# A change to a kernel

A Trainium2 kernel in Tile. Each change is traced through the code before it is run; then its result is given, and at the end why.

## The inputs

The reference program's inputs, by name, type and shape:

~~~text
x: float32 [32, 512, 512]
adj: int32 [512, 512]
L0_gnn_W: float32 [512, 256]
L0_gnn_a: float32 [2, 256, 1]
L1_gnn_Wq: float32 [512, 512]
L1_gnn_bq: float32 [512]
L1_gnn_Wk: float32 [512, 512]
L1_gnn_bk: float32 [512]
L1_gnn_Wv: float32 [512, 512]
L1_gnn_bv: float32 [512]
L1_gnn_Wo: float32 [512, 512]
L1_gnn_bo: float32 [512]
~~~

## The kernel

This version passes the check below.

~~~python
import math
from contextlib import ExitStack
import concourse.bass as bass
import concourse.tile as tile
from concourse import mybir
from concourse.masks import make_identity
from concourse._compat import with_exitstack
F32 = mybir.dt.float32
AF = mybir.ActivationFunctionType
ALU = mybir.AluOpType
P = 128
EPS = 1e-5
ALPHA = 0.2
NEG = -1000000000.0
MASKED = -1e30
MIN_INIT = 3e38
@with_exitstack
def kernel_body(
    ctx: ExitStack,
    tc: tile.TileContext,
    x: bass.AP,
    xt: bass.AP,
    adj: bass.AP,
    w: bass.AP,
    wt: bass.AP,
    a: bass.AP,
    wqt: bass.AP,
    wkt: bass.AP,
    wvt: bass.AP,
    wot: bass.AP,
    bq: bass.AP,
    bk: bass.AP,
    bv: bass.AP,
    bo: bass.AP,
    out: bass.AP,
):
    nc = tc.nc
    B, N, F = x.shape
    F1 = w.shape[1]
    H = 8
    D = F // H
    NB = N // P
    FC = F // P
    OC = F1 // P
    NP = H // 2
    SCALE = 1.0 / math.sqrt(D)
    assert math.frexp(SCALE)[0] == 0.5 and D == 64
    const = ctx.enter_context(tc.tile_pool(name="const", bufs=1))
    io = ctx.enter_context(tc.tile_pool(name="io", bufs=1))
    act = ctx.enter_context(tc.tile_pool(name="act", bufs=1))
    prob = ctx.enter_context(tc.tile_pool(name="prob", bufs=2))
    small = ctx.enter_context(tc.tile_pool(name="small", bufs=4))
    ps_s = ctx.enter_context(tc.tile_pool(name="ps_s", bufs=3, space=bass.MemoryType.PSUM))
    ps_t = ctx.enter_context(tc.tile_pool(name="ps_t", bufs=2, space=bass.MemoryType.PSUM))
    ps_m = ctx.enter_context(tc.tile_pool(name="ps_m", bufs=3, space=bass.MemoryType.PSUM))
    ident = const.tile([P, P], F32, name="ident")
    make_identity(nc, ident)
    eps = const.tile([P, 1], F32, name="eps")
    nc.gpsimd.memset(eps, EPS)
    w_sb = const.tile([P, FC, F1 + 1], F32, name="w_sb")
    wn_sb = const.tile([P, FC, P], F32, name="wn_sb")
    mask0 = const.tile([P, NB, N], F32, name="mask0")
    mask1 = const.tile([P, NB, N], F32, name="mask1")
    wq_sb = const.tile([P, FC, F], F32, name="wq_sb")
    wk_sb = const.tile([P, FC, F], F32, name="wk_sb")
    wv_sb = const.tile([P, FC, F], F32, name="wv_sb")
    wo_sb = const.tile([P, FC, F], F32, name="wo_sb")
    bq_sb = const.tile([P, FC], F32, name="bq_sb")
    bk_sb = const.tile([P, FC], F32, name="bk_sb")
    bv_sb = const.tile([P, F], F32, name="bv_sb")
    bo_sb = const.tile([P, F], F32, name="bo_sb")
    def load_x(b):
        xt_sb = io.tile([P, FC, N], F32, name=f"xt_{b}", tag="xt")
        nc.sync.dma_start(xt_sb, xt[b].rearrange("(c p) n -> p c n", p=P))
        x_sb = io.tile([P, NB, F], F32, name=f"x_{b}", tag="x")
        nc.sync.dma_start(x_sb, x[b].rearrange("(c p) f -> p c f", p=P))
        return xt_sb, x_sb
    nc.sync.dma_start(w_sb[:, :, :F1], w.rearrange("(c p) o -> p c o", p=P))
    loaded = {0: load_x(0)}
    wt_sb = prob.tile([P, OC, F], F32, name="wt_sb", tag="e", bufs=1)
    nc.scalar.dma_start(wt_sb, wt.rearrange("(c p) f -> p c f", p=P))
    a_sb = const.tile([P, OC, 2], F32, name="a_sb")
    nc.scalar.dma_start(a_sb, a)
    adj_sb = act.tile([P, NB, N], adj.dtype, name="adj_sb", tag="x1t")
    nc.scalar.dma_start(adj_sb, adj.rearrange("(c p) n -> p c n", p=P))
    for c in range(NB):
        nc.vector.tensor_scalar(
            mask0[:, c, :], adj_sb[:, c, :], -1.0, -NEG, ALU.add, ALU.mult
        )
        nc.vector.tensor_scalar(
            mask1[:, c, :], adj_sb[:, c, :], 0.0, MASKED, ALU.is_equal, ALU.mult
        )
    for dst, src in ((wq_sb, wqt), (wk_sb, wkt), (wv_sb, wvt), (wo_sb, wot)):
        nc.scalar.dma_start(dst, src.rearrange("(c p) d -> p c d", p=P))
    nc.gpsimd.dma_start(bq_sb, bq)
    nc.gpsimd.dma_start(bk_sb, bk)
    nc.gpsimd.dma_start(bv_sb, bv.partition_broadcast(P))
    nc.gpsimd.dma_start(bo_sb, bo.partition_broadcast(P))
    pa = ps_m.tile([P, FC, 2], F32, name="pa", tag="m")
    for c in range(FC):
        for o in range(OC):
            nc.tensor.matmul(
                pa[:, c, :],
                wt_sb[:, o, c * P : (c + 1) * P],
                a_sb[:, o, :],
                start=(o == 0),
                stop=(o == OC - 1),
            )
    nc.vector.tensor_copy(w_sb[:, :, F1 : F1 + 1], pa[:, :, 0:1])
    for c in range(FC):
        nc.vector.tensor_copy(wn_sb[:, c, :], pa[:, c, 1:2].to_broadcast([P, P]))
    def matmul_f(ps, lhs, rhs):
        for c in range(FC):
            nc.tensor.matmul(ps, lhs(c), rhs(c), start=(c == 0), stop=(c == FC - 1))
    def layernorm(z, name):
        stats = small.tile([P, NB, 6], F32, name=f"stats_{name}", tag="stats")
        mv = small.tile([P, NB, 2], F32, name=f"mv_{name}", tag="mv")
        for i in range(NB):
            nc.vector.bn_stats(stats[:, i, :], z[:, i, :])
            nc.vector.bn_aggr(mv[:, i, :], stats[:, i, :])
        rstd = small.tile([P, NB], F32, name=f"rstd_{name}", tag="rstd")
        nc.scalar.activation(rstd, mv[:, :, 1], AF.Sqrt, bias=eps)
        nc.vector.reciprocal(rstd, rstd)
        for i in range(NB):
            nc.vector.tensor_scalar(
                z[:, i, :],
                z[:, i, :],
                mv[:, i, 0:1],
                rstd[:, i : i + 1],
                ALU.subtract,
                ALU.mult,
            )
    def exp_rows(p, scores, mask, total, name):
        least = small.tile([P, 1], F32, name=f"least_{name}", tag="least")
        nc.vector.tensor_tensor_reduce(
            out=p,
            in0=scores,
            in1=mask,
            scale=-1.0,
            scalar=MIN_INIT,
            op0=ALU.add,
            op1=ALU.min,
            accum_out=least,
        )
        nc.scalar.activation(p, p, AF.Exp, bias=least, scale=-1.0, accum_out=total)
    def transpose_rows(dst, src, c, name, engine):
        pt = ps_t.tile([P, NB * P], F32, name=f"pt_{name}", tag="t")
        for i in range(NB):
            nc.tensor.transpose(
                pt[:, i * P : (i + 1) * P], src[:, i, c * P : (c + 1) * P], ident
            )
        if engine == "act":
            nc.scalar.copy(dst, pt)
        else:
            nc.vector.tensor_copy(dst, pt)
    st = {}
    def layer0_scores(b):
        xt_sb, x_sb = loaded[b]
        h_sb = act.tile([P, NB, F1 + 1], F32, name=f"h_{b}", tag="h")
        z = act.tile([P, NB, F], F32, name=f"x1_{b}", tag="x1")
        for i in range(NB):
            ph = ps_m.tile([P, F1 + 1], F32, name=f"ph_{b}_{i}", tag="m")
            matmul_f(
                ph, lambda c: xt_sb[:, c, i * P : (i + 1) * P], lambda c: w_sb[:, c, :]
            )
            nc.scalar.copy(h_sb[:, i, :], ph)
            nc.gpsimd.tensor_tensor(
                z[:, i, F1:], x_sb[:, i, F1:], h_sb[:, i, :F1], ALU.add
            )
        pn = ps_m.tile([P, N], F32, name=f"pn_{b}", tag="m")
        matmul_f(pn, lambda c: wn_sb[:, c, :], lambda c: xt_sb[:, c, :])
        e = prob.tile([P, NB, N], F32, name=f"e_{b}", tag="e", bufs=1)
        total = small.tile([P, NB], F32, name=f"tot0_{b}", tag="total", bufs=6)
        for i in range(NB):
            ei = e[:, i, :]
            nc.scalar.activation(ei, pn, AF.Identity, bias=h_sb[:, i, F1 : F1 + 1])
            nc.vector.scalar_tensor_tensor(ei, ei, ALPHA, ei, ALU.mult, ALU.max)
        for i in range(NB):
            exp_rows(e[:, i, :], e[:, i, :], mask0[:, i, :], total[:, i : i + 1], f"0_{b}_{i}")
        nc.vector.reciprocal(total, total)
        st["l0", b] = h_sb, z, e, total
    def layer0_values(b):
        x_sb = loaded.pop(b)[1]
        h_sb, z, e, total = st.pop(("l0", b))
        et = prob.tile([P, NB, N], F32, name=f"et_{b}", tag="pt")
        for j in range(NB):
            transpose_rows(et[:, j, :], e, j, f"e_{b}_{j}", "act" if j % 2 else "dve")
        for i in range(NB):
            po = ps_m.tile([P, F1], F32, name=f"po_{b}_{i}", tag="m")
            for j in range(NB):
                nc.tensor.matmul(
                    po,
                    et[:, j, i * P : (i + 1) * P],
                    h_sb[:, j, :F1],
                    start=(j == 0),
                    stop=(j == NB - 1),
                )
            nc.vector.scalar_tensor_tensor(
                z[:, i, :F1], po, total[:, i : i + 1], x_sb[:, i, :F1], ALU.mult, ALU.add
            )
        layernorm(z, f"0_{b}")
        if b + 1 < B:
            loaded[b + 1] = load_x(b + 1)
        res = act.tile([P, NB, F], F32, name=f"res_{b}", tag="res", bufs=2)
        for i in range(NB):
            nc.gpsimd.tensor_tensor(res[:, i, :], z[:, i, :], bo_sb, ALU.add)
        st["x1", b] = z
        st["res", b] = res
    def transpose_x1(b):
        z = st.pop(("x1", b))
        x1t = act.tile([P, FC, N], F32, name=f"x1t_{b}", tag="x1t")
        for c in range(FC):
            transpose_rows(x1t[:, c, :], z, c, f"x1_{b}_{c}", "act" if c % 2 else "dve")
        st["x1t", b] = x1t
    def project_qk(b, hp):
        x1t = st["x1t", b]
        cols = slice(hp * P, (hp + 1) * P)
        for what, w_t, bias in (("q", wq_sb, bq_sb), ("k", wk_sb, bk_sb)):
            ps = ps_m.tile([P, N], F32, name=f"p{what}_{b}_{hp}", tag="m")
            matmul_f(ps, lambda c: w_t[:, c, cols], lambda c: x1t[:, c, :])
            t = act.tile([P, N], F32, name=f"{what}_{b}_{hp}", tag=what, bufs=3)
            if what == "q":
                nc.vector.tensor_scalar(
                    t, ps, bias[:, hp : hp + 1], SCALE, ALU.add, ALU.mult
                )
            else:
                nc.scalar.activation(t, ps, AF.Identity, bias=bias[:, hp : hp + 1])
            st[what, b, hp] = t
    def project_v(b):
        x1t = st["x1t", b]
        v = act.tile([P, NB, F], F32, name=f"v_{b}", tag="v", bufs=2)
        for i in range(NB):
            ps = ps_m.tile([P, F], F32, name=f"pv_{b}_{i}", tag="m")
            matmul_f(
                ps, lambda c: x1t[:, c, i * P : (i + 1) * P], lambda c: wv_sb[:, c, :]
            )
            nc.vector.tensor_tensor(v[:, i, :], ps, bv_sb, ALU.add)
        st["v", b] = v
    def head_scores(b, hp):
        q, k = st.pop(("q", b, hp)), st.pop(("k", b, hp))
        heads = []
        for j in range(2):
            p = prob.tile([P, NB, N], F32, name=f"p_{b}_{hp}_{j}", tag="p", bufs=4)
            total = small.tile([P, NB], F32, name=f"tot_{b}_{hp}_{j}", tag="total", bufs=6)
            heads.append((p, total))
        for i in range(NB):
            for j, (p, total) in enumerate(heads):
                rows = slice(j * D, (j + 1) * D)
                ps = ps_s.tile([P, N], F32, name=f"ps_{b}_{hp}_{i}_{j}", tag="s")
                nc.tensor.matmul(
                    ps, q[rows, i * P : (i + 1) * P], k[rows, :], start=True, stop=True
                )
                exp_rows(
                    p[:, i, :], ps, mask1[:, i, :], total[:, i : i + 1], f"{b}_{hp}_{i}_{j}"
                )
        for p, total in heads:
            nc.vector.reciprocal(total, total)
            for i in range(NB):
                nc.vector.tensor_scalar(
                    p[:, i, :], p[:, i, :], total[:, i : i + 1], None, ALU.mult
                )
        st["p", b, hp] = [p for p, _ in heads]
    def head_values(b, hp):
        v = st["v", b]
        if hp == 0:
            st["ot", b] = act.tile([P, NP, N], F32, name=f"ot_{b}", tag="ot")
        pts = []
        for j, p in enumerate(st.pop(("p", b, hp))):
            pt = prob.tile([P, NB, N], F32, name=f"pt_{b}_{hp}_{j}", tag="pt")
            for c in range(NB):
                transpose_rows(
                    pt[:, c, :], p, c, f"p_{b}_{hp}_{j}_{c}", "act" if c % 2 else "dve"
                )
            pts.append(pt)
        po = ps_m.tile([P, N], F32, name=f"pav_{b}_{hp}", tag="m")
        for j, pt in enumerate(pts):
            head = 2 * hp + j
            for c in range(NB):
                nc.tensor.matmul(
                    po[j * D : (j + 1) * D, :],
                    v[:, c, head * D : (head + 1) * D],
                    pt[:, c, :],
                    start=(c == 0),
                    stop=(c == NB - 1),
                )
        nc.scalar.copy(st["ot", b][:, hp, :], po)
    def finish(b):
        ot, res = st.pop(("ot", b)), st.pop(("res", b))
        for i in range(NB):
            ps = ps_m.tile([P, F], F32, name=f"pf_{b}_{i}", tag="m")
            matmul_f(
                ps, lambda c: ot[:, c, i * P : (i + 1) * P], lambda c: wo_sb[:, c, :]
            )
            nc.vector.tensor_tensor(res[:, i, :], ps, res[:, i, :], ALU.add)
        layernorm(res, f"1_{b}")
        nc.sync.dma_start(out[b].rearrange("(c p) f -> p c f", p=P), res)
    layer0_scores(0)
    layer0_values(0)
    transpose_x1(0)
    project_v(0)
    project_qk(0, 0)
    before = None
    for b in range(B):
        more = b + 1 < B
        for hp in range(NP):
            head_scores(b, hp)
            if hp + 1 < NP:
                project_qk(b, hp + 1)
            if before is not None:
                head_values(*before)
            before = (b, hp)
            if hp == 0 and b > 0:
                finish(b - 1)
            if more:
                if hp == 0:
                    layer0_scores(b + 1)
                elif hp == 1:
                    layer0_values(b + 1)
                elif hp == 2:
                    transpose_x1(b + 1)
                else:
                    project_v(b + 1)
                    project_qk(b + 1, 0)
    head_values(*before)
    finish(B - 1)
def kernel(
    x,
    adj,
    L0_gnn_W,
    L0_gnn_a,
    L1_gnn_Wq,
    L1_gnn_bq,
    L1_gnn_Wk,
    L1_gnn_bk,
    L1_gnn_Wv,
    L1_gnn_bv,
    L1_gnn_Wo,
    L1_gnn_bo,
):
    import numpy as np
    import concourse.bacc as bacc
    from concourse.bass_utils import run_bass_kernel_spmd
    x, adj, W, a, Wq, bq, Wk, bk, Wv, bv, Wo, bo = (
        np.asarray(v)
        for v in (
            x, adj, L0_gnn_W, L0_gnn_a, L1_gnn_Wq, L1_gnn_bq, L1_gnn_Wk, L1_gnn_bk,
            L1_gnn_Wv, L1_gnn_bv, L1_gnn_Wo, L1_gnn_bo,
        )
    )
    laid_out = {
        "x": x,
        "xt": x.transpose(0, 2, 1),
        "adj": adj,
        "w": W,
        "wt": W.T,
        "a": a.reshape(2, -1, P).transpose(2, 1, 0),
        "wqt": Wq.T,
        "wkt": Wk.T,
        "wvt": Wv.T,
        "wot": Wo.T,
        "bq": bq.reshape(-1, P).T,
        "bk": bk.reshape(-1, P).T,
        "bv": bv,
        "bo": bo,
    }
    nc = bacc.Bacc("TRN2", target_bir_lowering=False, num_devices=1)
    arrays, args = {}, []
    for name, v in laid_out.items():
        v = np.ascontiguousarray(v)
        arrays[f"in_{name}_dram"] = v
        args.append(
            nc.dram_tensor(
                f"in_{name}_dram", v.shape, mybir.dt.from_np(v.dtype), kind="ExternalInput"
            ).ap()
        )
    args.append(nc.dram_tensor("out_0_dram", x.shape, F32, kind="ExternalOutput").ap())
    with tile.TileContext(nc) as tc:
        kernel_body(tc, *args)
    r = run_bass_kernel_spmd(nc, [arrays], core_ids=[0])
    return r.results[0]["out_0_dram"]
~~~

## The check

Each version is built for the chip and then run in the instruction-level simulator with its race detector on. The run must end, and the outputs must be finite and agree with the reference within bounds. A version can fail by a data race, a semaphore race, a deadlock, NaN or inf, wrong values, a read of memory that it has not written, or a refusal by the build. The simulator fills memory that was never written with NaN and refuses most reads of bytes that still belong to an earlier tile. Tile gives a tile its slot at its first write; tiles of one tag take their slots in the order in which the code first writes them, while other ready work may be reordered; a deadlock over slots is found when the kernel is built.

## Change 1, to the kernel above

~~~diff
--- before.py
+++ after.py
@@ -6,9 +6,11 @@
 from concourse.masks import make_identity
 from concourse._compat import with_exitstack
 F32 = mybir.dt.float32
+BF16 = mybir.dt.bfloat16
 AF = mybir.ActivationFunctionType
 ALU = mybir.AluOpType
 P = 128
+G = 32
 EPS = 1e-5
 ALPHA = 0.2
 NEG = -1000000000.0
@@ -35,6 +37,9 @@
     out: bass.AP,
 ):
     nc = tc.nc
+    def _prelu(out, in_, bias):
+        nc.scalar.activation(out, in_, AF.Identity, bias=bias)
+        nc.vector.scalar_tensor_tensor(out, out, ALPHA, out, ALU.mult, ALU.max)
     B, N, F = x.shape
     F1 = w.shape[1]
     H = 8
@@ -50,52 +55,74 @@
     act = ctx.enter_context(tc.tile_pool(name="act", bufs=1))
     prob = ctx.enter_context(tc.tile_pool(name="prob", bufs=2))
     small = ctx.enter_context(tc.tile_pool(name="small", bufs=4))
-    ps_s = ctx.enter_context(tc.tile_pool(name="ps_s", bufs=3, space=bass.MemoryType.PSUM))
-    ps_t = ctx.enter_context(tc.tile_pool(name="ps_t", bufs=2, space=bass.MemoryType.PSUM))
-    ps_m = ctx.enter_context(tc.tile_pool(name="ps_m", bufs=3, space=bass.MemoryType.PSUM))
+    dram = ctx.enter_context(tc.tile_pool(name="dram", bufs=2, space=bass.MemoryType.DRAM))
+    ps_s = ctx.enter_context(tc.tile_pool(name="ps_s", bufs=4, space=bass.MemoryType.PSUM))
+    ps_m = ctx.enter_context(tc.tile_pool(name="ps_m", bufs=4, space=bass.MemoryType.PSUM))
+    ctx.enter_context(tc.manual_schedule(engines={mybir.EngineType.PE}))
     ident = const.tile([P, P], F32, name="ident")
     make_identity(nc, ident)
     eps = const.tile([P, 1], F32, name="eps")
     nc.gpsimd.memset(eps, EPS)
-    w_sb = const.tile([P, FC, F1 + 1], F32, name="w_sb")
-    wn_sb = const.tile([P, FC, P], F32, name="wn_sb")
-    mask0 = const.tile([P, NB, N], F32, name="mask0")
-    mask1 = const.tile([P, NB, N], F32, name="mask1")
+    w_sb = const.tile([P, FC, 2 + F1], F32, name="w_sb")
+    mask0 = const.tile([P, NB, N], BF16, name="mask0")
+    mask0t = const.tile([P, NB, N], BF16, name="mask0t")
+    mask1 = const.tile([P, NB, N], BF16, name="mask1")
     wq_sb = const.tile([P, FC, F], F32, name="wq_sb")
     wk_sb = const.tile([P, FC, F], F32, name="wk_sb")
     wv_sb = const.tile([P, FC, F], F32, name="wv_sb")
     wo_sb = const.tile([P, FC, F], F32, name="wo_sb")
     bq_sb = const.tile([P, FC], F32, name="bq_sb")
+    bqs_sb = const.tile([P, FC], F32, name="bqs_sb")
     bk_sb = const.tile([P, FC], F32, name="bk_sb")
-    bv_sb = const.tile([P, F], F32, name="bv_sb")
+    bv_sb = const.tile([P, FC], F32, name="bv_sb")
     bo_sb = const.tile([P, F], F32, name="bo_sb")
-    def load_x(b):
+    st = {}
+    def load_xt(b):
         xt_sb = io.tile([P, FC, N], F32, name=f"xt_{b}", tag="xt")
         nc.sync.dma_start(xt_sb, xt[b].rearrange("(c p) n -> p c n", p=P))
-        x_sb = io.tile([P, NB, F], F32, name=f"x_{b}", tag="x")
+        st["xt", b] = xt_sb
+    def load_x(b):
+        x_sb = io.tile([P, NB, F], F32, name=f"x_{b}", tag="x", bufs=3)
         nc.sync.dma_start(x_sb, x[b].rearrange("(c p) f -> p c f", p=P))
-        return xt_sb, x_sb
-    nc.sync.dma_start(w_sb[:, :, :F1], w.rearrange("(c p) o -> p c o", p=P))
-    loaded = {0: load_x(0)}
-    wt_sb = prob.tile([P, OC, F], F32, name="wt_sb", tag="e", bufs=1)
+        st["x1", b] = x_sb
+    nc.sync.dma_start(w_sb[:, :, 2:], w.rearrange("(c p) o -> p c o", p=P))
+    load_xt(0)
+    load_x(0)
+    wt_sb = prob.tile([P, OC, F], F32, name="wt_sb", tag="pt", bufs=1)
     nc.scalar.dma_start(wt_sb, wt.rearrange("(c p) f -> p c f", p=P))
     a_sb = const.tile([P, OC, 2], F32, name="a_sb")
     nc.scalar.dma_start(a_sb, a)
-    adj_sb = act.tile([P, NB, N], adj.dtype, name="adj_sb", tag="x1t")
+    adj_sb = prob.tile([P, NB, N], adj.dtype, name="adj_sb", tag="t", bufs=2)
     nc.scalar.dma_start(adj_sb, adj.rearrange("(c p) n -> p c n", p=P))
+    adjp_sb = prob.tile([P, NB, N], adj.dtype, name="adjp_sb", tag="t", bufs=2)
+    for g in range(4):
+        nc.scalar.dma_start(
+            adjp_sb[g * G : (g + 1) * G],
+            adj[g * P : (g + 1) * P].rearrange("(i q) n -> q i n", q=G),
+        )
+    maskf = prob.tile([P, NB, N], F32, name="maskf", tag="et", bufs=1)
     for c in range(NB):
         nc.vector.tensor_scalar(
-            mask0[:, c, :], adj_sb[:, c, :], -1.0, -NEG, ALU.add, ALU.mult
-        )
+            maskf[:, c, :], adj_sb[:, c, :], -1.0, -NEG, ALU.add, ALU.mult
+        )
+        nc.vector.tensor_copy(mask0[:, c, :], maskf[:, c, :])
+    for c in range(NB):
         nc.vector.tensor_scalar(
-            mask1[:, c, :], adj_sb[:, c, :], 0.0, MASKED, ALU.is_equal, ALU.mult
-        )
-    for dst, src in ((wq_sb, wqt), (wk_sb, wkt), (wv_sb, wvt), (wo_sb, wot)):
+            mask1[:, c, :].rearrange("p (g i q) -> p i g q", g=4, i=NB),
+            adjp_sb[:, c, :].rearrange("p (i g q) -> p i g q", g=4, i=NB),
+            0.0,
+            MASKED,
+            ALU.is_equal,
+            ALU.mult,
+        )
+    for dst, src in ((wv_sb, wvt), (wq_sb, wqt), (wk_sb, wkt), (wo_sb, wot)):
         nc.scalar.dma_start(dst, src.rearrange("(c p) d -> p c d", p=P))
     nc.gpsimd.dma_start(bq_sb, bq)
     nc.gpsimd.dma_start(bk_sb, bk)
-    nc.gpsimd.dma_start(bv_sb, bv.partition_broadcast(P))
+    with nc.allow_non_contiguous_dma(reason="512 numbers, once"):
+        nc.gpsimd.dma_start(bv_sb, bv.rearrange("(c p) -> p c", p=P))
     nc.gpsimd.dma_start(bo_sb, bo.partition_broadcast(P))
+    nc.vector.tensor_scalar(bqs_sb, bq_sb, SCALE, None, ALU.mult)
     pa = ps_m.tile([P, FC, 2], F32, name="pa", tag="m")
     for c in range(FC):
         for o in range(OC):
@@ -106,12 +133,19 @@
                 start=(o == 0),
                 stop=(o == OC - 1),
             )
-    nc.vector.tensor_copy(w_sb[:, :, F1 : F1 + 1], pa[:, :, 0:1])
-    for c in range(FC):
-        nc.vector.tensor_copy(wn_sb[:, c, :], pa[:, c, 1:2].to_broadcast([P, P]))
+    nc.vector.tensor_copy(w_sb[:, :, :2], pa)
+    for j in range(NB):
+        pm = ps_m.tile([P, N], F32, name=f"pm_{j}", tag="m")
+        for i in range(NB):
+            nc.tensor.transpose(
+                pm[:, i * P : (i + 1) * P], maskf[:, i, j * P : (j + 1) * P], ident
+            )
+        nc.scalar.copy(mask0t[:, j, :], pm)
     def matmul_f(ps, lhs, rhs):
         for c in range(FC):
             nc.tensor.matmul(ps, lhs(c), rhs(c), start=(c == 0), stop=(c == FC - 1))
+    def psum(name):
+        return ps_m.tile([P, N], F32, name=name, tag="m")
     def layernorm(z, name):
         stats = small.tile([P, NB, 6], F32, name=f"stats_{name}", tag="stats")
         mv = small.tile([P, NB, 2], F32, name=f"mv_{name}", tag="mv")
@@ -130,10 +164,9 @@
                 ALU.subtract,
                 ALU.mult,
             )
-    def exp_rows(p, scores, mask, total, name):
-        least = small.tile([P, 1], F32, name=f"least_{name}", tag="least")
+    def minus_max(out, scores, mask, least):
         nc.vector.tensor_tensor_reduce(
-            out=p,
+            out=out,
             in0=scores,
             in1=mask,
             scale=-1.0,
@@ -142,187 +175,259 @@
             op1=ALU.min,
             accum_out=least,
         )
-        nc.scalar.activation(p, p, AF.Exp, bias=least, scale=-1.0, accum_out=total)
-    def transpose_rows(dst, src, c, name, engine):
-        pt = ps_t.tile([P, NB * P], F32, name=f"pt_{name}", tag="t")
-        for i in range(NB):
-            nc.tensor.transpose(
-                pt[:, i * P : (i + 1) * P], src[:, i, c * P : (c + 1) * P], ident
-            )
-        if engine == "act":
-            nc.scalar.copy(dst, pt)
-        else:
-            nc.vector.tensor_copy(dst, pt)
-    st = {}
-    def layer0_scores(b):
-        xt_sb, x_sb = loaded[b]
-        h_sb = act.tile([P, NB, F1 + 1], F32, name=f"h_{b}", tag="h")
-        z = act.tile([P, NB, F], F32, name=f"x1_{b}", tag="x1")
-        for i in range(NB):
-            ph = ps_m.tile([P, F1 + 1], F32, name=f"ph_{b}_{i}", tag="m")
-            matmul_f(
-                ph, lambda c: xt_sb[:, c, i * P : (i + 1) * P], lambda c: w_sb[:, c, :]
-            )
-            nc.scalar.copy(h_sb[:, i, :], ph)
-            nc.gpsimd.tensor_tensor(
-                z[:, i, F1:], x_sb[:, i, F1:], h_sb[:, i, :F1], ALU.add
-            )
-        pn = ps_m.tile([P, N], F32, name=f"pn_{b}", tag="m")
-        matmul_f(pn, lambda c: wn_sb[:, c, :], lambda c: xt_sb[:, c, :])
-        e = prob.tile([P, NB, N], F32, name=f"e_{b}", tag="e", bufs=1)
-        total = small.tile([P, NB], F32, name=f"tot0_{b}", tag="total", bufs=6)
-        for i in range(NB):
-            ei = e[:, i, :]
-            nc.scalar.activation(ei, pn, AF.Identity, bias=h_sb[:, i, F1 : F1 + 1])
-            nc.vector.scalar_tensor_tensor(ei, ei, ALPHA, ei, ALU.mult, ALU.max)
-        for i in range(NB):
-            exp_rows(e[:, i, :], e[:, i, :], mask0[:, i, :], total[:, i : i + 1], f"0_{b}_{i}")
-        nc.vector.reciprocal(total, total)
-        st["l0", b] = h_sb, z, e, total
-    def layer0_values(b):
-        x_sb = loaded.pop(b)[1]
-        h_sb, z, e, total = st.pop(("l0", b))
-        et = prob.tile([P, NB, N], F32, name=f"et_{b}", tag="pt")
+    def transpose_blocks(t, i, src):
+        nc.vector.transpose(
+            t[:, :, :, i, :].rearrange("p r c q -> p c r q"),
+            src.rearrange("p (c r k) -> p c r k", r=4, k=G),
+        )
+    def move_one(dst, t):
+        for g in range(4):
+            for r in range(4):
+                nc.sync.dma_start(
+                    dst[r * G : (r + 1) * G, g], t[g * G : (g + 1) * G, r]
+                )
+    def move_pair(dst, t):
+        for g in range(4):
+            for r in range(4):
+                nc.sync.dma_start(
+                    dst[r * G : (r + 1) * G, g], t[g * G : (g + 1) * G, r]
+                )
+    def l0_project(b, i):
+        if i == 0:
+            h_sb = act.tile([P, NB, F1 + 3], F32, name=f"h_{b}", tag="h")
+            nc.gpsimd.memset(h_sb[:, :, F1 + 2 :], 1.0)
+            st["h", b] = h_sb
+        xt_sb, h_sb, z = st["xt", b], st["h", b], st["x1", b]
+        ph = ps_m.tile([P, 2 + F1], F32, name=f"ph_{b}_{i}", tag="m")
+        matmul_f(ph, lambda c: xt_sb[:, c, i * P : (i + 1) * P], lambda c: w_sb[:, c, :])
+        nc.scalar.copy(h_sb[:, i, : F1 + 2], ph)
+        nc.gpsimd.tensor_tensor(
+            z[:, i, F1:], z[:, i, F1:], h_sb[:, i, 2 : F1 + 2], ALU.add
+        )
+    def l0_maxima(b):
+        h_sb = st["h", b]
+        d = dram.tile([P, NB, 2], F32, name=f"d_att_{b}", tag="datt")
+        nc.sync.dma_start(d, h_sb[:, :, :2])
+        rows = io.tile([P, 3, N], F32, name=f"rows_{b}", tag="xt")
+        row = rows[:, :2].rearrange("p a (n i k) -> p (a n) i k", i=NB, k=2)
+        nc.gpsimd.dma_start(row, d.partition_broadcast(P))
+        least = small.tile([P, NB], F32, name=f"least0_{b}", tag="least0", bufs=2)
+        for i in range(NB):
+            e = prob.tile([P, N], F32, name=f"e_{b}_{i}", tag="p", bufs=6)
+            _prelu(e.rearrange('p (i n) -> p i n', i=NB), row[:, :, :, 1].rearrange('p n i -> p i n'), h_sb[:, i, 0:1])
+            minus_max(e, e, mask0[:, i, :], least[:, i : i + 1])
+        dl = dram.tile([P, NB], F32, name=f"d_least_{b}", tag="dleast")
+        nc.sync.dma_start(dl, least)
+        et = prob.tile([P, NB, N], F32, name=f"et_{b}", tag="et", bufs=1)
         for j in range(NB):
-            transpose_rows(et[:, j, :], e, j, f"e_{b}_{j}", "act" if j % 2 else "dve")
-        for i in range(NB):
-            po = ps_m.tile([P, F1], F32, name=f"po_{b}_{i}", tag="m")
-            for j in range(NB):
-                nc.tensor.matmul(
-                    po,
-                    et[:, j, i * P : (i + 1) * P],
-                    h_sb[:, j, :F1],
-                    start=(j == 0),
-                    stop=(j == NB - 1),
-                )
-            nc.vector.scalar_tensor_tensor(
-                z[:, i, :F1], po, total[:, i : i + 1], x_sb[:, i, :F1], ALU.mult, ALU.add
-            )
+            _prelu(et[:, j, :].rearrange('p (i n) -> p i n', i=NB), row[:, :, :, 0].rearrange('p n i -> p i n'), h_sb[:, j, 1:2])
+            nc.gpsimd.tensor_tensor(et[:, j, :], et[:, j, :], mask0t[:, j, :], ALU.add)
+        st["l0", b] = et, dl, rows
+    def l0_weights(b):
+        et, dl, rows = st["l0", b]
+        row = rows[:, 2].rearrange("p (n i) -> p n i", i=NB)
+        nc.gpsimd.dma_start(row, dl.partition_broadcast(P))
+        for j in range(NB):
+            e = et[:, j, :].rearrange("p (i n) -> p i n", i=NB)
+            nc.vector.tensor_tensor(e, e, row.rearrange("p n i -> p i n"), ALU.add)
+            nc.scalar.activation(et[:, j, :], et[:, j, :], AF.Exp)
+    def l0_values(b, i):
+        h_sb, z = st["h", b], st["x1", b]
+        et = st["l0", b][0]
+        po = ps_m.tile([P, F1 + 1], F32, name=f"po_{b}_{i}", tag="m")
+        for j in range(NB):
+            nc.tensor.matmul(
+                po,
+                et[:, j, i * P : (i + 1) * P],
+                h_sb[:, j, 2:],
+                start=(j == 0),
+                stop=(j == NB - 1),
+            )
+        inv = small.tile([P, 1], F32, name=f"inv0_{b}_{i}", tag="inv0", bufs=2)
+        nc.vector.reciprocal(inv, po[:, F1:])
+        nc.vector.scalar_tensor_tensor(
+            z[:, i, :F1], po[:, :F1], inv, z[:, i, :F1], ALU.mult, ALU.add
+        )
+    def l0_end(b):
+        z = st["x1", b]
         layernorm(z, f"0_{b}")
-        if b + 1 < B:
-            loaded[b + 1] = load_x(b + 1)
-        res = act.tile([P, NB, F], F32, name=f"res_{b}", tag="res", bufs=2)
-        for i in range(NB):
-            nc.gpsimd.tensor_tensor(res[:, i, :], z[:, i, :], bo_sb, ALU.add)
-        st["x1", b] = z
-        st["res", b] = res
-    def transpose_x1(b):
-        z = st.pop(("x1", b))
-        x1t = act.tile([P, FC, N], F32, name=f"x1t_{b}", tag="x1t")
-        for c in range(FC):
-            transpose_rows(x1t[:, c, :], z, c, f"x1_{b}_{c}", "act" if c % 2 else "dve")
+        t = prob.tile([P, 4, FC, NB, G], F32, name=f"x1t_b_{b}", tag="et", bufs=1)
+        for i in range(NB):
+            transpose_blocks(t, i, z[:, i, :])
+        x1t = act.tile([P, 4, FC, NB, G], F32, name=f"x1t_{b}", tag="x1t", bufs=2)
+        move_one(x1t, t)
         st["x1t", b] = x1t
-    def project_qk(b, hp):
+        for i in range(NB):
+            nc.gpsimd.tensor_tensor(z[:, i, :], z[:, i, :], bo_sb, ALU.add)
+    def project(b, hp, what):
         x1t = st["x1t", b]
         cols = slice(hp * P, (hp + 1) * P)
-        for what, w_t, bias in (("q", wq_sb, bq_sb), ("k", wk_sb, bk_sb)):
-            ps = ps_m.tile([P, N], F32, name=f"p{what}_{b}_{hp}", tag="m")
-            matmul_f(ps, lambda c: w_t[:, c, cols], lambda c: x1t[:, c, :])
-            t = act.tile([P, N], F32, name=f"{what}_{b}_{hp}", tag=what, bufs=3)
-            if what == "q":
-                nc.vector.tensor_scalar(
-                    t, ps, bias[:, hp : hp + 1], SCALE, ALU.add, ALU.mult
+        w_t = wq_sb if what == "q" else wk_sb
+        ps = psum(f"p{what}_{b}_{hp}")
+        matmul_f(
+            ps,
+            lambda c: w_t[:, c, cols],
+            lambda c: x1t[:, :, c].rearrange("p g i q -> p g (i q)"),
+        )
+        t = act.tile([P, N], F32, name=f"{what}_{b}_{hp}", tag=what, bufs=2)
+        if what == "q":
+            nc.scalar.activation(
+                t, ps, AF.Identity, bias=bqs_sb[:, hp : hp + 1], scale=SCALE
+            )
+        else:
+            nc.scalar.activation(t, ps, AF.Identity, bias=bk_sb[:, hp : hp + 1])
+        st[what, b, hp] = t
+    def project_v(b, i):
+        x1t = st["x1t", b]
+        v = act.tile([P, F], F32, name=f"v_{b}_{i}", tag="v", bufs=6)
+        ps = psum(f"pv_{b}_{i}")
+        matmul_f(
+            ps,
+            lambda c: x1t[:, i, c].rearrange("p i q -> p (i q)"),
+            lambda c: wv_sb[:, c, :],
+        )
+        nc.scalar.copy(v, ps)
+        st["v", b, i] = v
+    def head_scores(b, hp, i):
+        q, k = st["q", b, hp], st["k", b, hp]
+        if i == 0:
+            st["t", b, hp] = prob.tile(
+                [P, 4, 2, FC, NB, G], F32, name=f"t_{b}_{hp}", tag="t", bufs=2
+            )
+            st["tot", b, hp] = small.tile(
+                [P, 2, NB], F32, name=f"tot_{b}_{hp}", tag="total", bufs=3
+            )
+        t, total = st["t", b, hp], st["tot", b, hp]
+        pss = []
+        for j in range(2):
+            rows = slice(j * D, (j + 1) * D)
+            ps = ps_s.tile([P, N], F32, name=f"ps_{b}_{hp}_{i}_{j}", tag="s")
+            nc.tensor.matmul(
+                ps, q[rows, i * P : (i + 1) * P], k[rows, :], start=True, stop=True
+            )
+            pss.append(ps)
+        pp = []
+        for j in range(2):
+            name = f"{b}_{hp}_{i}_{j}"
+            p = prob.tile([P, N], F32, name=f"p_{name}", tag="p", bufs=6)
+            least = small.tile([P, 1], F32, name=f"least_{name}", tag="least", bufs=6)
+            minus_max(p, pss[j], mask1[:, i, :], least)
+            nc.scalar.activation(
+                p, p, AF.Exp, bias=least, scale=-1.0, accum_out=total[:, j, i : i + 1]
+            )
+            pp.append(p)
+        for j in range(2):
+            transpose_blocks(t[:, :, j], i, pp[j])
+        if i == NB - 1:
+            nc.vector.reciprocal(total, total)
+            d = dram.tile([2, P, NB], F32, name=f"d_tot_{b}_{hp}", tag="dtot")
+            nc.sync.dma_start(d.rearrange("j p i -> p j i"), total)
+            inv = act.tile([P, P, NB], F32, name=f"inv_{b}_{hp}", tag="row", bufs=2)
+            for j in range(2):
+                nc.gpsimd.dma_start(
+                    inv[j * D : (j + 1) * D], d[j].partition_broadcast(D)
                 )
-            else:
-                nc.scalar.activation(t, ps, AF.Identity, bias=bias[:, hp : hp + 1])
-            st[what, b, hp] = t
-    def project_v(b):
-        x1t = st["x1t", b]
-        v = act.tile([P, NB, F], F32, name=f"v_{b}", tag="v", bufs=2)
-        for i in range(NB):
-            ps = ps_m.tile([P, F], F32, name=f"pv_{b}_{i}", tag="m")
-            matmul_f(
-                ps, lambda c: x1t[:, c, i * P : (i + 1) * P], lambda c: wv_sb[:, c, :]
-            )
-            nc.vector.tensor_tensor(v[:, i, :], ps, bv_sb, ALU.add)
-        st["v", b] = v
-    def head_scores(b, hp):
-        q, k = st.pop(("q", b, hp)), st.pop(("k", b, hp))
-        heads = []
-        for j in range(2):
-            p = prob.tile([P, NB, N], F32, name=f"p_{b}_{hp}_{j}", tag="p", bufs=4)
-            total = small.tile([P, NB], F32, name=f"tot_{b}_{hp}_{j}", tag="total", bufs=6)
-            heads.append((p, total))
-        for i in range(NB):
-            for j, (p, total) in enumerate(heads):
-                rows = slice(j * D, (j + 1) * D)
-                ps = ps_s.tile([P, N], F32, name=f"ps_{b}_{hp}_{i}_{j}", tag="s")
-                nc.tensor.matmul(
-                    ps, q[rows, i * P : (i + 1) * P], k[rows, :], start=True, stop=True
-                )
-                exp_rows(
-                    p[:, i, :], ps, mask1[:, i, :], total[:, i : i + 1], f"{b}_{hp}_{i}_{j}"
-                )
-        for p, total in heads:
-            nc.vector.reciprocal(total, total)
-            for i in range(NB):
-                nc.vector.tensor_scalar(
-                    p[:, i, :], p[:, i, :], total[:, i : i + 1], None, ALU.mult
-                )
-        st["p", b, hp] = [p for p, _ in heads]
+            st["inv", b, hp] = inv
+            pt = prob.tile([P, 4, 2, FC, NB, G], F32, name=f"pt_{b}_{hp}", tag="pt", bufs=1)
+            move_pair(pt, st.pop(("t", b, hp)))
+            st["pt", b, hp] = pt
     def head_values(b, hp):
-        v = st["v", b]
-        if hp == 0:
-            st["ot", b] = act.tile([P, NP, N], F32, name=f"ot_{b}", tag="ot")
-        pts = []
-        for j, p in enumerate(st.pop(("p", b, hp))):
-            pt = prob.tile([P, NB, N], F32, name=f"pt_{b}_{hp}_{j}", tag="pt")
-            for c in range(NB):
-                transpose_rows(
-                    pt[:, c, :], p, c, f"p_{b}_{hp}_{j}_{c}", "act" if c % 2 else "dve"
-                )
-            pts.append(pt)
-        po = ps_m.tile([P, N], F32, name=f"pav_{b}_{hp}", tag="m")
-        for j, pt in enumerate(pts):
-            head = 2 * hp + j
-            for c in range(NB):
+        pt, inv = st.pop(("pt", b, hp)), st.pop(("inv", b, hp))
+        po = psum(f"pav_{b}_{hp}")
+        for c in range(NB):
+            for j in range(2):
+                head = 2 * hp + j
                 nc.tensor.matmul(
                     po[j * D : (j + 1) * D, :],
-                    v[:, c, head * D : (head + 1) * D],
-                    pt[:, c, :],
+                    st["v", b, c][:, head * D : (head + 1) * D],
+                    pt[:, :, j, c, :, :].rearrange("p g i q -> p g (i q)"),
                     start=(c == 0),
                     stop=(c == NB - 1),
                 )
-        nc.scalar.copy(st["ot", b][:, hp, :], po)
-    def finish(b):
-        ot, res = st.pop(("ot", b)), st.pop(("res", b))
-        for i in range(NB):
-            ps = ps_m.tile([P, F], F32, name=f"pf_{b}_{i}", tag="m")
-            matmul_f(
-                ps, lambda c: ot[:, c, i * P : (i + 1) * P], lambda c: wo_sb[:, c, :]
-            )
-            nc.vector.tensor_tensor(res[:, i, :], ps, res[:, i, :], ALU.add)
-        layernorm(res, f"1_{b}")
-        nc.sync.dma_start(out[b].rearrange("(c p) f -> p c f", p=P), res)
-    layer0_scores(0)
-    layer0_values(0)
-    transpose_x1(0)
-    project_v(0)
-    project_qk(0, 0)
+        ot = act.tile([P, N], F32, name=f"ot_{b}_{hp}", tag="ot", bufs=5)
+        nc.vector.tensor_tensor(
+            ot.rearrange("p (g i q) -> p g i q", g=4, i=NB),
+            po.rearrange("p (g i q) -> p g i q", g=4, i=NB),
+            inv.rearrange("p (g q) i -> p g i q", g=4),
+            ALU.mult,
+        )
+        st["ot", b, hp] = ot
+    def finish(b, i):
+        z = st["x1", b]
+        ps = psum(f"pf_{b}_{i}")
+        matmul_f(
+            ps, lambda c: st["ot", b, c][:, i * P : (i + 1) * P], lambda c: wo_sb[:, c, :]
+        )
+        nc.vector.tensor_tensor(z[:, i, :], ps, z[:, i, :], ALU.add)
+        if i == NB - 1:
+            layernorm(z, f"1_{b}")
+            nc.sync.dma_start(out[b].rearrange("(c p) f -> p c f", p=P), z)
+    def qk(b, hp):
+        project(b, hp, "q")
+        project(b, hp, "k")
+    for i in range(NB):
+        l0_project(0, i)
+    load_xt(1)
+    load_x(1)
+    l0_maxima(0)
+    pb = psum("pb")
+    matmul_f(pb, lambda c: bv_sb[:, c : c + 1].to_broadcast([P, P]), lambda c: wo_sb[:, c, :])
+    nc.vector.tensor_tensor(bo_sb, pb, bo_sb, ALU.add)
+    l0_weights(0)
+    for i in range(NB):
+        l0_values(0, i)
+    l0_end(0)
+    qk(0, 0)
+    project_v(0, 0)
+    project_v(0, 1)
     before = None
     for b in range(B):
         more = b + 1 < B
         for hp in range(NP):
-            head_scores(b, hp)
-            if hp + 1 < NP:
-                project_qk(b, hp + 1)
+            head_scores(b, hp, 0)
+            head_scores(b, hp, 1)
+            if hp == 0 and more:
+                for i in range(NB):
+                    l0_project(b + 1, i)
+                l0_maxima(b + 1)
+            elif hp == 1:
+                project_v(b, 3)
+                if b + 2 < B:
+                    load_xt(b + 2)
+                if more:
+                    for i in range(NB):
+                        l0_values(b + 1, i)
+            elif hp == 2 and b > 0:
+                for i in range(1, NB):
+                    finish(b - 1, i)
+            elif hp == 3 and more:
+                qk(b + 1, 0)
+            head_scores(b, hp, 2)
+            head_scores(b, hp, 3)
             if before is not None:
                 head_values(*before)
             before = (b, hp)
-            if hp == 0 and b > 0:
-                finish(b - 1)
-            if more:
-                if hp == 0:
-                    layer0_scores(b + 1)
-                elif hp == 1:
-                    layer0_values(b + 1)
-                elif hp == 2:
-                    transpose_x1(b + 1)
-                else:
-                    project_v(b + 1)
-                    project_qk(b + 1, 0)
+            if hp == 0:
+                qk(b, 1)
+                if more:
+                    l0_weights(b + 1)
+                project_v(b, 2)
+            elif hp == 1:
+                if more:
+                    l0_end(b + 1)
+                qk(b, 2)
+                if b > 0:
+                    finish(b - 1, 0)
+            elif hp == 2:
+                qk(b, 3)
+                if b + 2 < B:
+                    load_x(b + 2)
+            elif more:
+                project_v(b + 1, 0)
+                project_v(b + 1, 1)
     head_values(*before)
-    finish(B - 1)
+    for i in range(NB):
+        finish(B - 1, i)
 def kernel(
     x,
     adj,
~~~

### Trace

1. Hunks in order.
- Constants `BF16`, `G = 32`, and `_prelu` (ScalarE Identity, then VectorE max).
- Pools: `dram` added, `ps_t` dropped, `ps_s` and `ps_m` at 4 each, PE under `manual_schedule`. `io` is not in the diff.
- `w_sb` becomes `[P, FC, 2 + F1]`, masks become bf16, `mask0t` and `bqs_sb` are new, and `bv_sb` is `[P, FC]`.
- `load_xt` and `load_x` are split: tag "xt" keeps the pool default, tag "x" gets `bufs=3`.
- Mask set-up uses tags "t" and "et"; `mask1` is permuted; `pm` transposes fill `mask0t`.
- `transpose_blocks`, `move_one` and `move_pair` replace the PE transposes.
- Layer 0 is split into `l0_project`, `l0_maxima`, `l0_weights`, `l0_values` and `l0_end`; `rows` takes tag "xt".
- Heads use VectorE transposes, and 1/total travels through DRAM.
- The driver is reordered, with loads ahead.

2. Shapes. `z[:, i, F1:]` plus `h_sb[:, i, 2 : F1 + 2]` needs F = 2·F1. The masks and the `(c r k)` split with `FC` make N = F = 512, so F1 = 256, FC = NB = 4, OC = 2.

3. PSUM. The pools hold 4 + 4 = 8 banks. `ph` takes 258·4 = 1032 bytes, `po` 257·4 = 1028, and the rest at most 2048. Eight banks of 2 KiB is what the Trainium skill's PSUM page gives, so this fits.

4. SBUF, in bytes per partition, with tiny tiles rounded up to 32.
- const: 512 + 32 + 4128 + 3·4096 + 4·8192 + 4·32 + 2048 + 32 = 51936.
- io: 8192 + 3·8192 = 32768.
- act: h 4160, x1t 16384, q 4096, k 4096, v 12288, row 4096, ot 10240; 55360.
- prob: pt 16384, t 32768, et 8192, p 12288; 69632.
- small: stats 384, mv 128, rstd 128, least0 64, inv0 64, least 192, total 96; 1056.

The total is 210752 against about 208 KiB, so about 2,100 bytes are left.

5. Do the block transposes place data correctly? `transpose_blocks` gives `t[g*32+k, r, c, i, q] = src[g*32+q, c*128+r*32+k]`. The move `dst[r*32.., g] <- t[g*32.., r]` puts that at partition r·32+k, index (g, c, i, q). For c = 1, r = 2, k = 3 the feature is 195 and the partition 67, and 128 + 67 = 195. A node i·128+g·32+q sits at position g·128+i·32+q. All sixteen (g, r) blocks are written, so nothing is left unfilled. `move_pair` carries the extra j dimension unchanged.

6. Does `mask1` use the same order? `adjp_sb[g*32+q, i]` is adjacency row g·128+i·32+q. Score chunk i' row p is position i'·128+p, which is node (p//32)·128+i'·32+p%32, the same row. Columns are written through `(g i q)` from `(i g q)`, so they agree too. In `head_values`, `v` chunk c is `x1t[:, c, ...]`, matching the key positions, and `ot` is written through `"p (g i q) -> p g i q"` from an identical split of `po`. That leaves `ot` in position order.

7. Suspicion from step 6: does `finish` then mix orders, since `z` is in node order? In `pt`, the first free index g comes from the score row's partition group and i from the score chunk. Score row partition g·32+q of chunk i is node g·128+i·32+q. So `pt` flattened (g i q) is g·128+i·32+q, node order. Step 6's last sentence was wrong: `ot` is already in node order, and `z` agrees. `inv` is `[p, (g q), i]`, indexed by score partition g·32+q and chunk i, which matches as well.

8. Layer 0 values. `row[.., 1]` with bias `h[:, i, 0:1]` gives row scores; `row[.., 0]` with `h[:, j, 1:2]` gives their transpose. `least` is minus the maximum, and adding it per column node before Exp is right. The ones column, `h_sb[:, :, F1 + 2 :]`, is memset before `l0_values` reads `h_sb[:, j, 2:]`, so the denominator is `po[:, F1:]`. Values hold.

9. Slots of tag "xt". `io` has `bufs=1`, and neither `io.tile([P, FC, N], ..., tag="xt")` nor `io.tile([P, 3, N], ..., tag="xt")` overrides it: one slot. First trip of the driver:
- `load_xt(0)`: xt_0 takes the slot.
- `l0_project(0, 0..3)`: last reads of xt_0, after which it can be released.
- `load_xt(1)`: the DMA into xt_1 is its first write, so xt_1 takes the slot.
- `l0_maxima(0)`: `nc.gpsimd.dma_start(row, ...)` is the first write of rows_0, so rows_0 must follow xt_1.

When is xt_1 released? Its only readers are the `ph` matmuls of `l0_project(1, 0..3)`, issued in the loop at b = 0, hp = 0.

10. Can `l0_project(1, ...)` run before rows_0 exists? PE follows the written order, where `l0_values(0, i)` comes first. Those matmuls read `et`, made by `_prelu(et[:, j, :]..., row[:, :, :, 0]...)`, a read of rows_0. So rows_0 waits for xt_1's release, which waits for `l0_project(1)`, behind `l0_values(0)`, which waits for rows_0.

Could freer PE ordering break it? Tag "h" also has one slot. `l0_project(1, 0)` first-writes h_1, which needs h_0 released, and h_0's last reader is `l0_values(0, 3)`. At least the copies out of `ph` stay behind rows_0, and the written PE order already closes the cycle.

Could rows_0 be written before xt_1? First writes within a tag follow code order, and `load_xt(1)` precedes `l0_maxima(0)`. The cycle stands.

11. A middle trip for comparison. At b = 0, hp = 0, `l0_maxima(1)` writes rows_1 after `l0_project(1)`, and `l0_weights(1)` is its last reader. `load_xt(2)` comes at hp = 1, after both. In the loop the order xt, rows, xt is clean; only the prologue inverts it.

12. Other tags. "x" has three slots: x_0, x_1, then x_2 at hp = 2 of b = 0; x_3 at b = 1, hp = 2 takes x_0's, after `finish(0, 1..3)`. "et" goes maskf, et_0, x1t_b_0, et_1 in order, each reader ahead of the next writer. "t" starts with adj_sb and adjp_sb, both consumed by the masks. No second cycle appears.

13. Weighing. Values, masks and space hold on paper. The slot cycle xt_1 → `l0_project(1)` → `l0_values(0)` → rows_0 → xt_1 lies in straight-line prologue code and does not depend on timing. The forecast is a deadlock, found while the kernel is scheduled at build, before any simulated value.

Verdict before the run: it deadlocks (chance of passing: 4 in 100).

### Result

The version deadlocked.

~~~text
DeadlockException: Deadlock detected!
Tile h_1_390 (needed by I-391, InstMemset from kernel.py::198) is waiting for a slot of tag 'h' of pool 'act' (bufs=1); all of that tag's slots are held by h_0_172.
Tile x_3_1481 (needed by I-1482, InstDMACopy from kernel.py::86) is waiting for a slot of tag 'x' of pool 'io' (bufs=3); all of that tag's slots are held by x_0_103, x_1_204, x_2_833.
Tile rows_0_208 (needed by I-209, InstDMACopy from kernel.py::213) is waiting for a slot of tag 'xt' of pool 'io' (bufs=1); all of that tag's slots are held by xt_1_202.
If the tiles on a line above must be live at the same time, raise bufs= for their tag or give some of them another tag.
  line 482, in kernel: with tile.TileContext(nc) as tc:
~~~

## Trying a fix

Steps 9 and 10 found this fault: rows_0_208 waits behind xt_1_202 in the single slot of tag 'xt'. Its h_1_390 line is the same cycle, since h_0_172 ends at l0_values(0, 3). x_3_1481 waits downstream, as finish(0, 3) never frees x_0_103.

~~~diff
--- before.py
+++ after.py
@@ -368,5 +368,4 @@
     for i in range(NB):
         l0_project(0, i)
-    load_xt(1)
     load_x(1)
     l0_maxima(0)
@@ -375,4 +374,5 @@
     nc.vector.tensor_tensor(bo_sb, pb, bo_sb, ALU.add)
     l0_weights(0)
+    load_xt(1)
     for i in range(NB):
         l0_values(0, i)
~~~

The prologue now writes xt_0, rows_0, xt_1, the order the loop already keeps; rows_0 ends in l0_weights(0), and l0_project(1) comes later. No bytes are added, so the step 4 total of 210752 stands. Recounts of tags x, h, v, ot, t, pt and q find each last reader in time. The remaining risk is a value error or race that the deadlock hid. Chance of passing: 88 in 100.

The patched version passed the check.

The run confirms that the patched order builds and that values and races pass in the simulator; the patched version was not run on a chip. The patch cures the fault: xt_1 now follows the last reader of `rows_0`. It gives up only the placement of `load_xt(1)` ahead of `l0_maxima(0)`. The call could also stand in the loop before `l0_project(b + 1, i)` at b = 0, hp = 0; no run tested that.

## Why change 1 failed

The deciding rule is that a tag with one slot hands it over in the code order of first writes, and only after the holder's last use. It comes from the check's statement and the `bufs=1` of `io`. Before the change tag "xt" held only `xt` tiles: `load_x(b + 1)` stood in `layer0_values(b)`, after `layer0_scores(b)` had read the old one, and no `rows` tile shared the slot.

On a chip. The build stops while the instructions are being ordered, so no program exists and nothing reaches a chip.

The trace in hindsight. Steps 9 and 10 decided it, and the passing run of the patched version, with only `load_xt(1)` moved, bears them out. Step 4's sum recounts to 210752, with about 2,100 bytes left, so a second "xt" slot of 8192 bytes would not have fitted.

Step 6 is false where it says "That leaves `ot` in position order"; it is node order, as step 7 corrected. Step 13 is loose where it places the whole cycle in prologue code: `l0_project(1, i)` is written in the loop at b = 0, hp = 0, as step 9 says. Step 12's "No second cycle appears" holds: the run passed with `load_x` and tag "x" left alone. The pass also bears out the values of steps 5 to 8.

To carry over. When a first write is moved or a tile joins a tag, list the tag's first writes in code order. Before each tile that finds the slots full, at least one tile that holds a slot must reach its last use without depending on the waiting tile, whether through data, an engine's order or another tag. With one slot, the holder's last use must not depend on the next tile in the list.
